# A change to a kernel

A Trainium2 kernel in raw Bass. Each change is traced through the code before it is run; then its result is given, and at the end why.

## The inputs

The reference program's inputs, by name, type and shape:

~~~text
L0_attn_x: float32 [2, 512, 256]
L0_attn_w_qkv: float32 [768, 256]
L0_attn_w_out: float32 [256, 256]
L0_ffn_Wg: float32 [16, 256]
L0_ffn_W1: float32 [16, 176, 256]
L0_ffn_W3: float32 [16, 176, 256]
L0_ffn_W2: float32 [16, 256, 176]
L0_ffn_Ws1: float32 [352, 256]
L0_ffn_Ws3: float32 [352, 256]
L0_ffn_Ws2: float32 [256, 352]
L0_c: float32 [2, 256]
L0_wmod: float32 [256, 1536]
L1_attn_Wq: float32 [256, 256]
L1_attn_bq: float32 [256]
L1_attn_Wk: float32 [16, 256]
L1_attn_bk: float32 [16]
L1_attn_Wv: float32 [16, 256]
L1_attn_bv: float32 [16]
L1_attn_Wo: float32 [256, 256]
L1_attn_bo: float32 [256]
L1_ffn_w12: float32 [8, 256, 256]
L1_ffn_w3: float32 [8, 256, 128]
L1_ffn_router_w: float32 [8, 256]
L1_ffn_expert_bias: float32 [8]
L1_ffn_sw1: float32 [1024, 256]
L1_ffn_sw2: float32 [1024, 256]
L1_ffn_sw3: float32 [256, 1024]
L1_c: float32 [2, 256]
L1_wmod: float32 [256, 1536]
~~~

## The kernel

This version passes the check below. Parts that the changes do not touch are left out, as marked.

~~~python
from contextlib import ExitStack
import numpy as np
import concourse.bass as bass
from concourse import mybir
F32 = mybir.dt.float32
F32R = mybir.dt.float32r
I32 = mybir.dt.int32
ACT = mybir.ActivationFunctionType
ALU = mybir.AluOpType
X = mybir.AxisListType.X
P = 128
B, S, D = 2, 512, 256
KC = D // P
NT = S // P
# ... lines 15 to 36 left out
EXPERTS = [16, 8]
# ... lines 38 to 46 left out
EARLY = 2
EU = 2 * EARLY
CONSTS = 27
RSQRT_MAGIC = float(0x5F3759DF)
def build(nc, io, out):
    ctx = ExitStack()
    with ctx:
# ... lines 54 to 57 left out
        PS = ctx.enter_context(nc.psum_tensor("PS", [P, 8, 512], F32))
        qk0_scr = nc.dram_tensor("qk0_scr", [UNITS, ROWS, 2, S], F32, kind="Internal").ap()
        q1_scr = nc.dram_tensor("q1_scr", [UNITS, ROWS, S], F32, kind="Internal").ap()
        k1_scr = nc.dram_tensor("k1_scr", [B, 2, DH, S], F32, kind="Internal").ap()
        mx_scr = [nc.dram_tensor(f"mx{l}_scr", [UNITS, 2, S], F32, kind="Internal").ap() for l in range(2)]
        x = sb("x", [P, B, NT, D])
        ident = sb("ident", [P, P])
        identR = sb("identR", [P, P], F32R)
        maskR = sb("maskR", [P, 5 * KEYS0 + 3 * P], F32R)
        mask0 = [maskR[:, 0:2 * KEYS0], maskR[:, KEYS0:3 * KEYS0]]
        mask0T = maskR[:, 3 * KEYS0:5 * KEYS0]
        mask1 = maskR[:, 5 * KEYS0:5 * KEYS0 + 2 * P]
        mask1T = maskR[:, 5 * KEYS0 + 2 * P:]
        headmask = sb("headmask", [P, H])
        zeroR = sb("zeroR", [P, P], F32R)
        tri = sb("tri", [P, 16, 16])
        esel = sb("esel", [P, P + 1])
        ct = sb("ct", [P, 2, KC, B])
        sc = sb("sc", [P, 2, KC, B])
        wmod = [sb(f"wmod{l}", [P, KC, 6 * D]) for l in range(2)]
# ... lines 78 to 85 stand in the diff
        wout = [[sb(f"wout{l}_{n}", [P, OC, D], F32R) for n in ("hi", "lo")] for l in range(2)]
        wq1 = [sb(f"wq1_{n}", [P, KC, D], F32R) for n in ("hi", "lo")]
        wkv1 = sb("wkv1", [P, KC, P + DH])
        wg = [sb(f"wg{l}", [P, KC, EXPERTS[l]]) for l in range(2)]
        bq = sb("bq", [P, KC])
        bqs = sb("bqs", [P, KC])
        bk = sb("bk", [P, 1])
        bv = sb("bv", [P, DH])
        bo = sb("bo", [P, D])
        ebias = sb("ebias", [P, EXPERTS[1]])
        stats = sb("stats", [P, B, NT, 6])
        mv = sb("mv", [P, B, NT, 2])
        ve = sb("ve", [P, B, NT])
        rs = sb("rs", [P, B, NT])
        nt_ = sb("nt", [P, B, NT])
# ... lines 101 to 106 stand in the diff
        qF = w_raw[:, :, :].rearrange("p k n -> p (k n)").rearrange("p (m t) -> p m t", t=S)
        qk = [sb(f"qk_slot{s}", [P, 2 * S + WIN], F32R) for s in range(SLOTS)]
        k1 = sb("k1", [P, B, S], F32R)
        qm = [sb(f"q_masked{s}", [P, S], F32R) for s in range(SLOTS)]
        V = sb("V", [P, NT, UNITS, DH])
        Vs = [sb(f"V_slot{s}", [P, NT, VW]) for s in range(SLOTS)]
        V1 = sb("V1", [P, NT, B, VW])
        nmx = sb("nmx", [P, UNITS * NT])
        mxT = [sb(f"mxT_{n}", [H * NT, B, P], F32R) for n in ("hi", "lo")]
        pr = [sb(f"pr{s}", [P, SPAN1]) for s in range(2)]
        scb = [w.rearrange("p (n q) -> p n q", q=P) for w in (pr[0][:, 0:KC * B * P], hF[:, 0, 0, :])]
        o_parts = sb("o_parts", [P, 3, S])
        oF, oR, oN = (o_parts[:, i, :] for i in range(3))
        oT = [[w[:, :, :, :].rearrange("p k b t -> p (k b t)").rearrange("p (c t) -> p c t", t=S) for w in hR],
              [w[:, :, :] for w in qkR]]
        mask_raw = pr[1][:, 0:3 * KEYS0 + 3 * P]
        xnb = [xn[:, :, :], o_parts[:, 0:2, :].rearrange("p a t -> p (a t)").rearrange("p (t d) -> p t d", d=D)]
        ytmp = xn
# ... lines 125 to 127 left out
        masked = sb("masked", [P, B * NT, 16])
# ... lines 129 to 136 left out
        gact = [pr[b][:, 0:S] for b in range(B)]
        gu = [pr[b][:, S:2 * S] for b in range(B)]
        hid = [xn[:, 2 * b:2 * b + 2, :].rearrange("p t d -> p (t d)") for b in range(B)]
        hidR = [[qkR[a][:, b, :] for a in range(2)] for b in range(B)]
        in_names = ["ct", "wmod0a", "wmod0b", "wmod1", "x0", "x1", "wqkv", "ident", "mask", "csel", "tri", "esel", "headmask", "wout0", "wq1",
                    "wkv1", "wout1", "wg0", "wg1", "bq", "bk", "bv", "bo", "ebias"]
        loaded = {n: sem(f"ld_{n}") for n in in_names}
# ... lines 144 to 152 left out
        mod_ps = sem("mod_ps")
        modT_taken = sem("modT_taken")
        gate_taken = sem("gate_taken")
        shifts1_taken = sem("shifts1_taken")
# ... lines 157 to 173 left out
        o_first = sem("o_first")
        y_ps = sem("y_ps")
        x_new = sem("x_new")
        lg_ps = sem("lg_ps")
        z_ready = sem("z_ready")
        ez_ready = sem("ez_ready")
        cp_ready = sem("cp_ready")
        cT_ps = sem("cT_ps")
        cT_ready = sem("cT_ready")
        cB_ps = sem("cB_ps")
        cB_ready = sem("cB_ready")
        out_written = sem("out_written")
        at = []
        for l in range(2):
            at.append({n: sem(f"at{l}_{n}") for n in (
                "qk0", "qk1", "qk2", "qk3", "qm", "s", "mxd", "mt", "mhi", "mlo", "mw0", "mw1", "st", "p", "vs", "o", "oe", "den",
                "rd", "od", "oh", "ol")})
        ff = []
# ... lines 192 to 198 stand in the diff
        block = ctx.enter_context(nc.Block())
        @block.sync
        def _(sp):
            def load(name, dst, src):
                sp.dma_start(dst, src).then_inc(loaded[name], 16)
            load("ct", ct[:, :, :, :], io["ct"])
            for b in range(B):
                load(f"x{b}", x[:, b, :, :], io["x"][b * S:(b + 1) * S, :].rearrange("(t p) d -> p t d", p=P))
            w0 = io["wmod0"].rearrange("(k p) n -> p k n", p=P)
            load("wmod0a", wmod[0][:, :, 0:2 * D], w0[:, :, 0:2 * D])
            load("ident", ident[:, :], io["ident"])
            load("wqkv", w_raw[:, :, :], io["wqkv"].rearrange("k p n -> p k n"))
            load("wmod0b", wmod[0][:, :, 2 * D:], w0[:, :, 2 * D:])
            load("mask", mask_raw, io["mask"])
            load("csel", csel_raw, io["csel"])
            load("wmod1", wmod[1][:, :, :], io["wmod1"].rearrange("(k p) n -> p k n", p=P))
            load("tri", tri[:, :, :], io["tri"])
            load("headmask", headmask[:, :], io["headmask"])
# ... lines 217 to 249 left out
            def load_keys_major(l, g, s):
                if not (isinstance(g, int) and g == 0):
# ... lines 252 to 271 left out
            def load_ffn(l, p, s, i):
                if not (isinstance(p, int) and p == 0):
                    sp.wait_ge(ff[l]["split"], 2 * p + s - 1)
                sp.dma_start(fw[s][:, :], io[f"ffn{l}"][bass.ds(i, 1), :, :].rearrange("a p n -> (a p) n"))\
                    .then_inc(ff[l][f"w{s}"], 16)
# ... lines 277 to 308 left out
        def _(pool):
# ... lines 310 to 317 left out
            pool.wait_ge(loaded["ident"], 16)
            nc.gpsimd.tensor_copy(identR[:, :], ident[:, :]).then_inc(consts, 1)
            pool.wait_ge(loaded["mask"], 16)
# ... lines 321 to 323 left out
            pool.wait_ge(loaded["csel"], 16)
# ... lines 325 to 332 left out
            for name, pair, raw in (("wout0", wout[0], w_flat[:, 0:OC, :]), ("wq1", wq1, w_flat[:, 0:KC, :]),
                                    ("wout1", wout[1], w_flat[:, 0:OC, :])):
                pool.wait_ge(loaded[name], 16)
# ... lines 336 to 338 left out
            def ge(s, value):
                if not (isinstance(value, int) and value <= 0):
                    pool.wait_ge(s, value)
# ... lines 342 to 359 left out
                        out_low(l, b, g - 2)
                if l == 0:
                    pool.wait_ge(v_taken, 2 * B)
                    quad(0, None)
                    quad(1, None)
                for b, (start, end) in enumerate(((2, BQ + 2), (BQ + 2, QUADS))):
                    with pool.Fori(start, end) as g:
                        quad(g, b)
                out_low(l, B - 1, QUADS - 2)
                out_low(l, B - 1, QUADS - 1)
            def weights_low(l, i, s):
                f = ff[l]
                if isinstance(i, int) and i < 2:
                    pool.wait_ge(f[f"w{s}"], 16)
                    pool.wait_ge(f["hi_w"], i + 1)
                else:
                    pool.wait_ge(f["hi_w"], i + 1)
                nc.gpsimd.tensor_tensor(fwR[s][1], fw[s][:, :], fwR[s][0].bitcast(F32), ALU.subtract)\
# ... lines 378 to 385 stand in the diff
            for l in range(2):
                attention(l)
                for i in range(EARLY):
                    weights_low(l, i, i)
                for u in range(EU):
                    early_unit(l, u, u % 2)
                    if u >= EU - 2:
                        weights_low(l, u, u % 2)
                with pool.Fori(EARLY, TILES[l] // 2) as p:
                    for s in range(2):
                        weights_low(l, 2 * p + s, s)
                if TILES[l] % 2:
                    weights_low(l, TILES[l] - 1, 0)
        @block.tensor
        def _(pe):
            def ge(s, value):
                if not (isinstance(value, int) and value <= 0):
                    pe.wait_ge(s, value)
# ... lines 404 to 407 left out
                    for a, b in PASSES:
                        ins = nc.tensor.matmul(dst, left(a, c), right(b, c), start=n == 0, stop=n == total - 1)
                        n += 1
                return ins
            def shifts(l, j, bank):
                col = (0, 1, 3, 4)[j // 2] * D + (j % 2) * P
                for k in range(KC):
                    ins = nc.tensor.matmul(PS[:, bank, (l * 8 + j) * B:(l * 8 + j + 1) * B], wmod[l][:, k, col:col + P],
                                           sc[:, l, k, :], start=k == 0, stop=k == KC - 1)
                return ins
            pe.wait_ge(sc_done, 1)
            pe.wait_ge(loaded["wmod0a"], 16)
            for j in range(4):
                ins = shifts(0, j, 7)
            ins.then_inc(mod_ps, 1)
            def shifts_rest0():
                pe.wait_ge(loaded["wmod0b"], 16)
                pe.wait_ge(q0F_ready, 4)
# ... lines 426 to 436 stand in the diff
                    pe.wait_ge(v_taken, 2 * B)
                else:
                    pe.wait_ge(loaded["wmod1"], 16)
                for g in range(2):
                    for b in range(B):
                        col = (2, 5)[g] * D
                        for k in range(KC):
                            ins = nc.tensor.matmul(PS[:, GATE_BANK[l] + g, b * D:(b + 1) * D],
                                                   scb[l][:, k * B + b, :],
                                                   wmod[l][:, k, col:col + D], start=k == 0, stop=k == KC - 1)
                ins.then_inc(mod_ps, 1)
            def norm_transposes(n):
                for b in range(B):
# ... lines 450 to 457 stand in the diff
                                                      xnb[b][:, t, c * P:(c + 1) * P], ident[:, :])
                    ins.then_inc(xt_ready, 1)
            norm_transposes(0)
            BANK0 = ((0, 1, 2, 3, 4, 5), (5, 6, 7, 5, 6, 7))
            def project0(b, m):
                if m == 0:
                    pe.wait_ge(hl_ready, 2 * b + 2)
                    pe.wait_ge(wqkv_ready, 1)
                if b and m == 0:
                    pe.wait_ge(v_taken, 2)
                if b and m >= 3:
                    pe.wait_ge(q0F_ready, m - 2)
                bank = BANK0[b][m]
                if m < 4:
                    product(PS[:, bank, :], lambda a, c: wqkv[a][:, c, m * P:(m + 1) * P],
                            lambda a, c: hR[a][:, c, b, :], KC).then_inc(proj, 1)
                    return
# ... lines 475 to 480 left out
            def project1(b, m):
                if m == 0:
                    pe.wait_ge(hl_ready, 2 * (4 + b) + 2)
                    if b == 0:
                        pe.wait_ge(x_new, 4)
                        pe.wait_ge(loaded["wkv1"], 16)
# ... lines 487 to 493 left out
                elif m == 2:
                    for c in range(KC):
                        ins = nc.tensor.matmul(PS[:, bank, :], wkv1[:, c, 0:P], hF[:, c, b, :],
                                               start=c == 0, stop=c == KC - 1)
                else:
                    for t in range(NT):
                        for c in range(KC):
                            ins = nc.tensor.matmul(PS[:, bank, t * DH:(t + 1) * DH], hF[:, c, b, t * P:(t + 1) * P],
# ... lines 502 to 538 left out
            def maxima_pass(l, beside):
# ... lines 540 to 544 left out
                for b in range(B):
                    pe.wait_ge(qhi, (0, 4 * B)[l] + (4, 3)[l] * (b + 1))
                    for s in range(SLOTS):
                        scores(l, BQ * b, s, b)
                        for work in beside[b][s]:
# ... lines 550 to 584 left out
            def values(l, g, s, b):
# ... lines 586 to 609 left out
            def values_pass(l):
                def second(g, b):
                    for s in range(SLOTS):
                        if s < SLOTS - 2:
                            keys_major(l, g, s + 2, b)
                        elif isinstance(g, int) and g == BQ - 1:
                            keys_major(l, g + 1, s + 2 - SLOTS, 1)
                        elif not (isinstance(g, int) and g == QUADS - 1):
                            keys_major(l, g + 1, s + 2 - SLOTS, b)
                        if s == 0 and not (isinstance(g, int) and g == 0):
                            denominators(l, g - 1)
                        values(l, g, s, b)
# ... lines 622 to 650 left out
            def logits(l):
                E = EXPERTS[l]
                pe.wait_ge(loaded[f"wg{l}"], 16)
                for b in range(B):
                    pe.wait_ge(h_ready[b], 2 * (2 * l + 1) + 2)
                    for t in range(NT):
                        for c in range(KC):
                            ins = nc.tensor.matmul(PS[:, LOGIT_BANK, (b * NT + t) * E:(b * NT + t + 1) * E],
                                                   hF[:, c, b, t * P:(t + 1) * P], wg[l][:, c, :],
                                                   start=c == 0, stop=c == KC - 1)
                ins.then_inc(lg_ps, 1)
            def combine_rows(l):
                pe.wait_ge(cp_ready, l + 1)
                for b in range(B):
                    for t in range(NT):
                        ins = nc.tensor.transpose(PS[0:SELK, 6 + b, t * P:(t + 1) * P], cparts[:, b, t, :], ident[:, :])
                    ins.then_inc(cT_ps, 1)
            def combine_table(l, h):
                for b in range(B):
                    if h == 0:
                        pe.wait_ge(cT_ready, 2 * l + 2)
                    else:
                        pe.wait_ge(cB_ready, b + 1)
                    nc.tensor.matmul(PS[:, 6 + b, :], cselR[:, h, :], cT[:, b, :], start=True, stop=True)\
                        .then_inc(cB_ps, 1)
            def zero(*banks):
                for bank in banks:
                    nc.tensor.matmul(PS[:, bank, :], zeroR[:, :], maskR[:, 0:S], start=True, stop=True)
# ... lines 679 to 687 stand in the diff
                        ge(f["early_lo"], u + 1)
                    else:
                        ge(f["lo"], u + 1 - EU)
                    for t in range(NT):
                        for i, (a, w) in enumerate(PASSES):
                            ins = nc.tensor.matmul(PS[:, 2 * b + t // 2, (t % 2) * D:(t % 2 + 1) * D],
                                                   hidR[b][a][:, t * P:(t + 1) * P], fwR[s][w][:, 2 * D:],
                                                   start=False, stop=True, skip_group_check=True)
                    ins.then_inc(f["w2"], 1)
                def up(p, s, b):
                    u = 4 * p + 2 * s + b
                    if b == 0:
                        ge(f["split"], 2 * p + s + 1)
                    for i, name in enumerate("gu"):
                        if i == 0:
                            ge(f["silu"], u)
# ... lines 704 to 710 stand in the diff
                                lambda a, c: hR[a][:, c, b, :], KC).then_inc(f[name], 1)
                def pair(p):
                    for s in range(2):
                        up(p, s, 0)
                        if s == 1:
                            down(p, 0, 1)
                        else:
                            down(p - 1, 1, 1)
                        up(p, s, 1)
                        down(p, s, 0)
                up(0, 0, 0)
                up(0, 0, 1)
                up(0, 1, 0)
                down(0, 0, 0)
                up(0, 1, 1)
                down(0, 0, 1)
                down(0, 1, 0)
                up(1, 0, 0)
# ... lines 729 to 731 left out
                combine_table(l, 0)
                down(1, 0, 0)
                if HALVES[l] > 1:
                    combine_table(l, 1)
                up(1, 1, 0)
                down(1, 0, 1)
                up(1, 1, 1)
                down(1, 1, 0)
                with pe.Fori(2, TILES[l] // 2) as p:
                    pair(p)
                p = TILES[l] // 2
                if TILES[l] % 2:
                    up(p, 0, 0)
                    down(p - 1, 1, 1)
                    up(p, 0, 1)
                    down(p, 0, 0)
                    down(p, 0, 1)
                else:
# ... lines 750 to 762 stand in the diff
            maxima_pass(1, ([[lambda m=m: project1(1, m)] for m in range(4)], [[]] * SLOTS))
            pe.wait_ge(k1_loaded, 16 * 2 * B)
            values_pass(1)
            out_projection(1)
            zero(0, 1, 2, 3)
            norm_transposes(3)
            logits(1)
            ffn(1)
        @block.scalar
        def _(act):
            def ge(s, value):
                if not (isinstance(value, int) and value <= 0):
                    act.wait_ge(s, value)
            act.wait_ge(loaded["ct"], 16)
            nc.scalar.activation(sc[:, :, :, :], ct[:, :, :, :], ACT.Silu).then_inc(sc_done, 1)
            def gates(l):
                act.wait_ge(mod_ps, l + 3)
                bank = GATE_BANK[l]
                for g in range(2):
                    nc.scalar.activation(gate[:, l, g, :, :].rearrange("p b d -> p (b d)"), PS[:, bank + g, :],
                                         ACT.Copy, scale=2.0).then_inc(gate_taken, 1)
            def norm(n):
# ... lines 785 to 790 left out
                for b in range(B):
                    if b:
                        act.wait_ge(xt_ready, 2 * n + 2)
                        act.wait_ge(modT_taken, (1, 2, 4, 4)[n])
                        for c in range(KC):
                            nc.scalar.activation(hF[:, c, 1, :], PS[:, 6 + c, :], ACT.Identity,
                                                 bias=modT[:, l, j + c, 1:2], scale=modT[:, l, j + 2 + c, 1:2])\
                                .then_inc(h_ready[1], 1)
                    for c in range(KC):
                        act.wait_ge(h_ready[b], 2 * n + c + 1)
                        nc.scalar.activation(hR[0][:, c, b, :], hF[:, c, b, :], ACT.Copy).then_inc(hi_ready, 1)
            act.wait_ge(loaded["wqkv"], 16)
            nc.scalar.activation(wqkv[0][:, :, :], w_raw[:, :, :], ACT.Copy).then_inc(wqkv_high, 1)
            norm(0)
            def mask_q(l, b, g, s):
# ... lines 806 to 809 left out
                nc.scalar.activation(qm[s][:, :], qkR[0][:, bass.ds(head // 2, 1), :].rearrange("p m t -> p (m t)").bitcast(F32),
                                     ACT.Copy, scale=headmask[:, bass.ds(4 * head + s, 1)]).then_inc(a["qm"], 1)
            def mask_first(l, b):
                act.wait_ge(qhi, (0, 4 * B)[l] + (4, 3)[l] * b + 2)
                act.wait_ge(loaded["headmask"], 16)
# ... lines 815 to 820 left out
            def max_high(l, b):
                a = at[l]
                act.wait_ge(a["mt"], b + 1)
                nc.scalar.activation(mxT[0][:, b, :], PS[0:H * NT, MAX_BANK[l], 0:P], ACT.Copy).then_inc(a["mhi"], 1)
# ... lines 825 to 828 left out
            def take_v(b):
                for i in range(2):
                    act.wait_ge(proj, 6 * b + 4 + i + 1)
                    for j in range(2):
                        ins = nc.scalar.activation(
                            V[:, 2 * i + j, b * H:(b + 1) * H, 0:DH],
                            PS[:, 4 + 2 * b + i, j * D:(j + 1) * D].rearrange("p (h d) -> p h d", d=DH), ACT.Copy)
                    ins.then_inc(v_taken, 1)
            for m in range(4):
                act.wait_ge(proj, m + 1)
                nc.scalar.activation(qkR[0][:, m, :], PS[:, m, :], ACT.Copy, scale=SCALE if m < 2 else 1.0).then_inc(qhi, 1)
            mask_first(0, 0)
            take_v(0)
            for m in range(4):
                act.wait_ge(proj, 6 + m + 1)
                nc.scalar.activation(q0F[:, m, :], PS[:, (5, 6, 7, 5)[m], :], ACT.Copy, scale=SCALE if m < 2 else 1.0)\
# ... lines 845 to 848 left out
            for m in range(4):
                act.wait_ge(scr0_written[m], 16 * 4)
                act.wait_ge(q0F_ready, m + 1)
                nc.scalar.activation(qkR[0][:, m, :], q0F[:, m, :], ACT.Copy).then_inc(qhi, 1)
# ... lines 853 to 873 left out
            def out_high(l, b, g):
                ge(at[l]["od"], g + 1)
                nc.scalar.activation(oT[b][0][:, bass.ds(g - BQ * b, 1), :].rearrange("p c t -> p (c t)"), oN[:, :],
                                     ACT.Copy).then_inc(at[l]["oh"], 1)
# ... lines 878 to 891 left out
            def take_rows(l):
                for b in range(B):
                    act.wait_ge(cT_ps, 2 * l + b + 1)
                    nc.scalar.activation(cT[:, b, :], PS[0:SELK, 6 + b, :], ACT.Copy).then_inc(cT_ready, 1)
            def take_table(l):
                for i in range(HALVES[l] * B):
                    act.wait_ge(cB_ps, l * HALVES[0] * B + i + 1)
                    nc.scalar.activation(cB[i % B][i // B], PS[:, 6 + i % B, :], ACT.Copy).then_inc(cB_ready, 1)
            def weights_high(l, p, s):
                f = ff[l]
                i = 2 * p + s
                ge(f[f"w{s}"], 16 * (p + 1))
                if isinstance(i, int) and i < 2:
                    if l:
                        act.wait_ge(ff[0]["w2"], 2 * TILES[0])
                else:
                    ge(f["w2"], 2 * (i - 1))
                nc.scalar.activation(fwR[s][0], fw[s][:, :], ACT.Copy).then_inc(f["hi_w"], 1)
            def ffn(l):
                f = ff[l]
                def silu(u, b):
                    ge(f["g"], u + 1)
                    nc.scalar.activation(gact[b], PS[:, 4, :], ACT.Silu).then_inc(f["silu"], 1)
                def high(u, b):
                    ge(f["w2"], u - 1)
                    nc.scalar.activation(hidR[b][0], hid[b], ACT.Copy).then_inc(f["hi"], 1)
# ... lines 918 to 925 stand in the diff
                    if isinstance(u, int) and u < EU + B:
                        ge(f["early_hid"], u - 1)
                    else:
                        ge(f["gu"], u - 1 - EU)
                    silu(u, b)
                    if routed:
                        ge(f["hid"], u + 1 - 2 * SHT[l])
                    else:
                        ge(f["gu"], u + 1 - EU)
                    high(u, b)
                def pair(p, one, following, kind=None, beside=(None, None)):
                    for s in range(2):
                        for b in range(B):
                            u = 4 * p + 2 * s + b
                            if one is unit:
                                unit(u, b, routed(l, p if kind is None else kind, s))
                            else:
                                one(u, b)
                            if s == 0 and beside[b]:
                                beside[b](l)
                            if b == 0 and (one is unit or s == 1) and (s == 0 or following):
                                weights_high(l, p + s, 1 - s)
                pair(0, early_unit, True)
                pairs = TILES[l] // 2
                pair(1, unit, True, beside=(take_rows, take_table))
                for start, end in SPANS[l]:
                    with act.Fori(start, end - (end == pairs)) as p:
                        pair(p, unit, True, start)
                pair(pairs - 1, unit, TILES[l] % 2)
                if TILES[l] % 2:
                    for b in range(B):
                        unit(4 * pairs + b, b, True)
            for i in range(2):
# ... lines 959 to 970 stand in the diff
            nc.scalar.activation(bqs[:, :], bq[:, :], ACT.Copy, scale=SCALE).then_inc(act_order, 1)
            act.wait_ge(act_order, 1)
            def take_q1(b):
                for m in range(3):
                    act.wait_ge(proj, 6 * B + 4 * b + m + 1)
                    bank = ((0, 1, 2), (7, 6, 7))[b][m]
                    bias, scale = (bqs[:, m:m + 1], SCALE) if m < 2 else (bk[:, :], 1.0)
                    nc.scalar.activation(qF[:, m, :], PS[:, bank, :], ACT.Identity, bias=bias, scale=scale).then_inc(qF_ready, 1)
            def q1_high(b):
                for m in range(3):
                    act.wait_ge(qF_ready, 3 * b + m + 1)
                    nc.scalar.activation(qkR[0][:, m, :], qF[:, m, :], ACT.Copy).then_inc(qhi, 1)
            take_q1(0)
            q1_high(0)
            mask_first(1, 0)
            act.wait_ge(qlo, 4 * B + 3)
            take_q1(1)
# ... lines 988 to 1005 left out
        def _(dve):
# ... lines 1007 to 1011 left out
            def ge(s, value):
                if not (isinstance(value, int) and value <= 0):
                    dve.wait_ge(s, value)
            tt, ts, stt = nc.vector.tensor_tensor, nc.vector.tensor_scalar, nc.vector.scalar_tensor_tensor
# ... lines 1016 to 1024 left out
            def norm(n):
                l, j = n // 2, 4 * (n % 2)
                dve.wait_ge(stats_done, B * (n + 1))
                for b in range(B):
                    for t in range(NT):
                        ins = nc.vector.bn_aggr(mv[:, b, t, :], stats[:, b, t, :])
                then(ins)
                v, r, w = ve[:, :, :], rs[:, :, :], nt_[:, :, :]
                then(ts(v, mv[:, :, :, 1], EPS, None, ALU.add))
                then(ts(r.bitcast(I32), v.bitcast(I32), 1, None, ALU.logical_shift_right))
                then(ts(r.bitcast(I32), r.bitcast(I32), -1.0, RSQRT_MAGIC, ALU.mult, ALU.add))
                for _ in range(3):
                    then(tt(w, r, r, ALU.mult))
                    then(stt(w, w, -0.5, v, ALU.mult, ALU.mult))
                    then(stt(r, w, 1.5, r, ALU.add, ALU.mult))
                stt(nm[:, :, :], mv[:, :, :, 0], -1.0, r, ALU.mult, ALU.mult).then_inc(rs_ready, 1)
                for t in range(NT):
                    ins = ts(xnb[0][:, t, :], x[:, 0, t, :], mv[:, 0, t, 0:1], rs[:, 0, t:t + 1], ALU.subtract, ALU.mult)
                ins.then_inc(xn_ready[0], 1)
                if n == 0:
# ... lines 1045 to 1050 stand in the diff
                       ALU.mult, ALU.add).then_inc(h_ready[0], 1)
                for b in range(B):
                    for c in range(KC):
                        dve.wait_ge(hi_ready, 2 * (2 * n + b) + c + 1)
                        tt(hR[1][:, c, b, :], hF[:, c, b, :], hR[0][:, c, b, :].bitcast(F32), ALU.subtract)\
                            .then_inc(hl_ready, 1)
            flatT = modT[:, :, :, :].rearrange("p l j b -> p (l j b)")
            def first_modulation():
                dve.wait_ge(mod_ps, 1)
                then(nc.vector.tensor_copy(flatT[:, 0:4 * B], PS[:, 7, 0:4 * B]))
                scales = modT[:, 0, 2:4, :]
                ts(scales, scales, 1.0, None, ALU.add).then_inc(modT_taken, 1)
                dve.wait_ge(modT_taken, 1)
            def modulation_rest0():
                dve.wait_ge(mod_ps, 2)
                then(nc.vector.tensor_copy(flatT[:, 4 * B:8 * B], PS[:, 5, 4 * B:8 * B]))
                scales = modT[:, 0, 6:8, :]
                ts(scales, scales, 1.0, None, ALU.add).then_inc(modT_taken, 1)
                dve.wait_ge(modT_taken, 2)
            def modulation1():
                dve.wait_ge(shifts1_taken, 1)
                for j in (2, 6):
                    scales = modT[:, 1, j:j + 2, :]
                    ts(scales, scales, 1.0, None, ALU.add).then_inc(modT_taken, 1)
                dve.wait_ge(modT_taken, 4)
            def gate_steps(l):
                g = gate[:, l, :, :, :].rearrange("p g b d -> p (g b d)")
                dve.wait_ge(gate_taken, 2 * (l + 1))
                ts(gsign, g, 0.0, 0.5, ALU.is_ge, ALU.subtract)
                then(stt(gabs, g, -1.0, g, ALU.mult, ALU.max))
                then(stt(g, gabs, 0.5, gsign, ALU.max, ALU.mult))
            for b in range(B):
                dve.wait_ge(loaded[f"x{b}"], 16)
# ... lines 1084 to 1101 left out
            def max_low(l, b):
                a = at[l]
                dve.wait_ge(a["mhi"], b + 1)
                tt(mxT[1][:, b, :], PS[0:H * NT, MAX_BANK[l], 0:P], mxT[0][:, b, :].bitcast(F32), ALU.subtract)\
# ... lines 1106 to 1111 left out
            def divide(l, g):
# ... lines 1113 to 1117 left out
                tt(oN[:, :], oF[:, :], oR[:, :], ALU.mult).then_inc(a["od"], 1)
# ... lines 1119 to 1134 left out
            for m in range(4):
                dve.wait_ge(qhi, m + 1)
                stt(qkR[1][:, m, :], PS[:, m, :], SCALE if m < 2 else 1.0, qkR[0][:, m, :].bitcast(F32),
                    ALU.mult, ALU.subtract).then_inc(qlo, 1)
            maxima_first(0, 0)
            maxima_rest(0, 0)
            for m in range(4):
                dve.wait_ge(qhi, 4 + m + 1)
                tt(qkR[1][:, m, :], q0F[:, m, :], qkR[0][:, m, :].bitcast(F32), ALU.subtract).then_inc(qlo, 1)
# ... lines 1144 to 1148 left out
            gate_steps(0)
            spread_silu(1)
            outputs_pass(0)
            def gated(b, l, which, banks, done, count):
                for i in range(2):
                    dve.wait_ge(done, count(i))
                    y = PS[:, banks + i, :].rearrange("p (t d) -> p t d", d=D)
                    tmp = ytmp[:, 2 * i:2 * i + 2, :]
                    if l == 1 and which == 0:
                        dve.wait_ge(loaded["bo"], 16)
                        then(tt(tmp, y, bo[:, :].unsqueeze(1).to_broadcast([P, 2, D]), ALU.add))
                        y = tmp
                    then(tt(tmp, y, gate[:, l, which, b, :].unsqueeze(1).to_broadcast([P, 2, D]), ALU.mult))
                    ins = tt(x[:, b, 2 * i:2 * i + 2, :], x[:, b, 2 * i:2 * i + 2, :], tmp, ALU.add)
                ins.then_inc(x_new, 1)
                if (l, which) != (1, 1):
                    dve.wait_ge(x_new, B * (2 * l + which) + b + 1)
                    statistics(b)
# ... lines 1167 to 1181 stand in the diff
            def combine_parts(c, E):
                rows = cparts[:, :, :, :].rearrange("p b t k -> p (b t) k")
                then(nc.vector.tensor_copy(cR[:, :, 0:E], c))
                hi = cR[:, :, 0:E].bitcast(F32)
                nc.vector.tensor_copy(rows[:, :, 0:E], hi)
                tt(rows[:, :, 16:16 + E], c, hi, ALU.subtract).then_inc(cp_ready, 1)
            def router0():
                E, G, T = EXPERTS[0], 4, B * NT
                dve.wait_ge(loaded["tri"], 16)
                dve.wait_ge(lg_ps, 1)
                raw = PS[:, LOGIT_BANK, 0:T * E].rearrange("p (t e) -> p t e", e=E)
                then(nc.vector.tensor_reduce(r4[0][:, :], raw, X, ALU.max))
                tt(lg[:, :, :], raw, r4[0][:, :].unsqueeze(2).to_broadcast([P, T, E]), ALU.subtract).then_inc(z_ready, 1)
                dve.wait_ge(ez_ready, 1)
                then(nc.vector.tensor_reduce(r4[1][:, :], ez[:, :, :], X, ALU.add))
                then(nc.vector.reciprocal(r4[1][:, :], r4[1][:, :]))
                then(tt(prob[:, :, :], ez[:, :, :], r4[1][:, :].unsqueeze(2).to_broadcast([P, T, E]), ALU.mult))
                p4 = prob[:, :, :].rearrange("p t (g e) -> p t g e", e=E // G)
                then(nc.vector.tensor_reduce(gs[:, :, :], p4, X, ALU.max))
                chosen = ranks(gs[:, :, :], 2, G, tri)
                spread = chosen.unsqueeze(3).to_broadcast([P, T, G, E // G])
                m4 = masked[:, :, :].rearrange("p t (g e) -> p t g e", e=E // G)
# ... lines 1204 to 1210 stand in the diff
                E, T = EXPERTS[1], B * NT
                dve.wait_ge(loaded["ebias"], 16)
                dve.wait_ge(ez_ready, 2)
                s = ez[:, :, 0:E]
                then(tt(masked[:, :, 0:E], s, ebias[:, :].unsqueeze(1).to_broadcast([P, T, E]), ALU.add))
                chosen = ranks(masked[:, :, 0:E], 2, E, tri)
                then(tt(prob[:, :, 0:E], s, chosen, ALU.mult))
                then(nc.vector.tensor_reduce(r4[0][:, :], prob[:, :, 0:E], X, ALU.add))
# ... lines 1219 to 1225 stand in the diff
                    ge(f["silu"], u + 1)
                    ge(f["u"], u + 1)
                    tt(hid[b] if half is None else gu[b], gact[b], PS[:, 5, :], ALU.mult).then_inc(f["gu"], 1)
                    if half is not None:
                        ge(f["gu"], u + 1 - EU)
                        tt(hid[b], gu[b], cB[b][half], ALU.mult).then_inc(f["hid"], 1)
                    ge(f["hi"], u + 1)
                    tt(hidR[b][1], hid[b], hidR[b][0].bitcast(F32), ALU.subtract).then_inc(f["lo"], 1)
                def pair(p, kind):
                    for s in range(2):
                        half = (s + SHT[l]) % HALVES[l] if routed(l, kind, s) else None
                        for b in range(B):
                            if half is not None and isinstance(p, int) and b == 0:
                                dve.wait_ge(cB_ready, sum(HALVES[:l + 1]) * B)
                            unit(4 * p + 2 * s + b, b, half)
                pair(1, 1)
                dve.wait_ge(cB_ready, sum(HALVES[:l + 1]) * B)
                for start, end in SPANS[l]:
                    with dve.Fori(start, end) as p:
                        pair(p, start)
                if TILES[l] % 2:
                    for b in range(B):
                        unit(4 * (TILES[l] // 2) + b, b, (TILES[l] - 1 - SHT[l]) % HALVES[l])
                for b in range(B):
                    gated(b, l, 1, 2 * b, f["w2"], lambda i: 2 * TILES[l] - 1 + b)
# ... lines 1251 to 1260 stand in the diff
            def q1_low(b):
                for m in range(3):
                    dve.wait_ge(qhi, 4 * B + 3 * b + m + 1)
                    tt(qkR[1][:, m, :], qF[:, m, :], qkR[0][:, m, :].bitcast(F32), ALU.subtract).then_inc(qlo, 1)
            def take_v1(b):
                dve.wait_ge(proj, 6 * B + 4 * b + 4)
                tt(V1[:, :, b, 0:DH], PS[:, (3, 6)[b], 0:NT * DH].rearrange("p (t d) -> p t d", d=DH),
                   bv[:, :].unsqueeze(1).to_broadcast([P, NT, DH]), ALU.add).then_inc(v1_taken, 1)
            q1_low(0)
            take_v1(0)
            maxima_first(1, 0)
            take_v1(1)
            maxima_rest(1, 0)
            q1_low(1)
            maxima_first(1, 1)
            max_low(1, 0)
            maxima_rest(1, 1)
            max_low(1, 1)
# ... lines 1279 to 1283 left out
def shape_tables():
# ... lines 1285 to 1293 left out
    tri = np.broadcast_to(np.tril(np.ones((16, 16)), -1), (P, 16, 16)).astype(np.float32)
# ... lines 1295 to 1299 left out
    return {"ident": np.eye(P, dtype=np.float32), "mask": mask, "tri": np.ascontiguousarray(tri), "esel": esel,
# ... lines 1301 to 1314 left out
def kernel(**inputs):
# ... lines 1316 to 1319 left out
    arrays = {
# ... lines 1321 to 1323 left out
        "wmod0": i["L0_wmod"], "wmod1": i["L1_wmod"],
# ... lines 1325 to 1344 left out
~~~

## The check

Each version is built for the chip and then run in the instruction-level simulator with its race detector on. The run must end, and the outputs must be finite and agree with the reference within bounds. A version can fail by a data race, a semaphore race, a deadlock, NaN or inf, wrong values, a read of memory that it has not written, or a refusal by the build. The simulator fills memory that was never written with NaN and refuses most reads of bytes that still belong to an earlier tile.

## Change 1, to the kernel above

~~~diff
--- before.py
+++ after.py
@@ -78,8 +78,6 @@
         modT = sb("modT", [P, 2, 8, B])
         gate = sb("gate", [P, 2, 2, B, D])
         gsign, gabs = (wmod[0][:, :, :].rearrange("p k n -> p (k n)")[:, i * 2 * B * D:(i + 1) * 2 * B * D] for i in range(2))
-        cmpA, cmpB = (wmod[l][:, :, :].rearrange("p k n -> p (k n)")[:, 0:B * NT * 16 * 16]
-                      .rearrange("p (t a b) -> p t a b", a=16, b=16) for l in range(2))
         w_raw = sb("w_raw", [P, KC, 3 * D])
         w_flat = w_raw[:, :, :].rearrange("p k n -> p (k n)").rearrange("p (c n) -> p c n", n=D)
         wqkv = [sb(f"wqkv_{n}", [P, KC, 3 * D], F32R) for n in ("hi", "lo")]
@@ -101,6 +99,9 @@
         nm = sb("nm", [P, B, NT])
         xn = sb("xn", [P, NT, D])
         hF = sb("hF", [P, KC, B, S])
+        cmpA, cmpB = (w.rearrange("p (t a b) -> p t a b", a=16, b=16)
+                      for w in (wmod[0][:, :, :].rearrange("p k n -> p (k n)")[:, 0:B * NT * 16 * 16],
+                                hF[:, :, :, :].rearrange("p k b t -> p (k b t)")))
         hR = [sb(f"h_{n}", [P, KC, B, S], F32R) for n in ("hi", "lo")]
         qkR = [sb(f"qk_{n}", [P, 4, S], F32R) for n in ("hi", "lo")]
         q0F = hF[:, :, :, :].rearrange("p k b t -> p (k b) t")
@@ -192,7 +193,7 @@
         for l in range(2):
             ff.append({n: sem(f"ff{l}_{n}") for n in (
                 "w0", "w1", "hi_w", "split", "g", "u", "silu", "gu", "hid", "hi", "lo", "w2",
-                "early_u", "early_hid", "early_lo")})
+                "early_hid", "early_lo")})
         SPANS = [[(2, TILES[0] // 2)], [(2, SHT[1] // 2), (SHT[1] // 2, TILES[1] // 2)]]
         def routed(l, p, s):
             return 2 * p + s >= SHT[l]
@@ -378,8 +379,6 @@
                     .then_inc(f["split"], 1)
             def early_unit(l, u, b):
                 f = ff[l]
-                pool.wait_ge(f["early_u"], u + 1)
-                nc.gpsimd.tensor_tensor(hid[b], gact[b], gu[b], ALU.mult).then_inc(f["early_hid"], 1)
                 pool.wait_ge(f["hi"], u + 1)
                 nc.gpsimd.tensor_tensor(hidR[b][1], hid[b], hidR[b][0].bitcast(F32), ALU.subtract)\
                     .then_inc(f["early_lo"], 1)
@@ -426,11 +425,10 @@
                 for j in range(4, 8):
                     ins = shifts(0, j, 5)
                 ins.then_inc(mod_ps, 1)
-            def shifts1(js):
-                pe.wait_ge(loaded["wmod1"], 16)
-                for j in js:
-                    ins = shifts(1, j, 0)
-                return ins
+            def shifts1():
+                for j in range(8):
+                    ins = shifts(1, j, 7)
+                ins.then_inc(mod_ps, 1)
             def gates(l):
                 pe.wait_ge(scb_done, l + 1)
                 if l == 0:
@@ -450,8 +448,8 @@
                     pe.wait_ge(xn_ready[b], n + 1)
                     if n == 0:
                         pe.wait_ge(loaded["ident"], 16)
-                        if b == 1:
-                            pe.wait_ge(modT_taken, 1)
+                    if b == 1 and n in (0, 2):
+                        pe.wait_ge((modT_taken, shifts1_taken)[n // 2], 1)
                     for c in range(KC):
                         for t in range(NT):
                             ins = nc.tensor.transpose(PS[:, 4 + 2 * b + c, t * P:(t + 1) * P],
@@ -679,9 +677,6 @@
             def ffn(l):
                 f = ff[l]
                 pe.wait_ge(hl_ready, 2 * (2 * (2 * l + 1) + 1) + 2)
-                if l == 0:
-                    pe.wait_ge(shifts1_taken, 1)
-                    zero(0)
                 def down(p, s, b):
                     u = 4 * p + 2 * s + b
                     if isinstance(u, int) and u < EU:
@@ -704,7 +699,7 @@
                         elif isinstance(u, int) and u == 0:
                             pe.wait_ge((z_ready, ez_ready)[l], l + 1)
                         elif isinstance(u, int) and u <= EU:
-                            ge(f["early_u"], u)
+                            ge(f["early_hid"], u)
                         else:
                             ge(f["gu"], u - EU)
                         product(PS[:, 4 + i, :], lambda a, c: fwR[s][a][:, i * D + c * P:i * D + (c + 1) * P],
@@ -750,13 +745,13 @@
                     down(p - 1, 1, 1)
             out_projection(0)
             gates(1)
-            shifts1(range(4))
+            zero(0, 3)
             norm_transposes(1)
-            shifts1(range(4, 8)).then_inc(mod_ps, 1)
             pe.wait_ge(gate_taken, 4)
-            zero(1, 2, 3)
+            zero(1, 2)
             logits(0)
             ffn(0)
+            shifts1()
             norm_transposes(2)
             for m in range(4):
                 project1(0, m)
@@ -918,8 +913,6 @@
                 def early_unit(u, b):
                     ge(f["early_hid"], u - 1)
                     silu(u, b)
-                    ge(f["u"], u + 1)
-                    nc.scalar.activation(gu[b], PS[:, 5, :], ACT.Copy).then_inc(f["early_u"], 1)
                     ge(f["early_hid"], u + 1)
                     high(u, b)
                 def unit(u, b, routed):
@@ -959,12 +952,12 @@
                 weights_high(0, 0, i)
             gates(1)
             norm(1)
-            act.wait_ge(mod_ps, 5)
-            nc.scalar.activation(modT[:, 1, :, :].rearrange("p j b -> p (j b)"), PS[:, 0, 8 * B:2 * 8 * B], ACT.Copy)\
-                .then_inc(shifts1_taken, 1)
             act.wait_ge(z_ready, 1)
             nc.scalar.activation(ez[:, :, :], lg[:, :, :], ACT.Exp).then_inc(ez_ready, 1)
             ffn(0)
+            act.wait_ge(mod_ps, 5)
+            nc.scalar.activation(modT[:, 1, :, :].rearrange("p j b -> p (j b)"), PS[:, 7, 8 * B:2 * 8 * B], ACT.Copy)\
+                .then_inc(shifts1_taken, 1)
             norm(2)
             act.wait_ge(loaded["bq"], 16)
             act.wait_ge(loaded["bk"], 16)
@@ -1045,6 +1038,8 @@
                     dve.wait_ge(wqkv_high, 1)
                     tt(wqkv[1][:, :, :], w_raw[:, :, :], wqkv[0][:, :, :].bitcast(F32), ALU.subtract).then_inc(wqkv_ready, 1)
                     first_modulation()
+                if n == 2:
+                    modulation1()
                 dve.wait_ge(xt_ready, 2 * n + 1)
                 for c in range(KC):
                     ts(hF[:, c, 0, :], PS[:, 4 + c, :], modT[:, l, j + 2 + c, 0:1], modT[:, l, j + c, 0:1],
@@ -1167,15 +1162,24 @@
             def add_attention(l):
                 for b in range(B):
                     gated(b, l, 0, 4 + 2 * b, y_ps, lambda i: 4 * l + 2 * b + i + 1)
-            def ranks(values, k, m, tril):
+            def early_product(l, u):
+                f = ff[l]
+                dve.wait_ge(f["silu"], u + 1)
+                dve.wait_ge(f["u"], u + 1)
+                tt(hid[u % 2], gact[u % 2], PS[:, 5, :], ALU.mult).then_inc(f["early_hid"], 1)
+            def ranks(values, k, m, tril, beside=lambda i: None):
                 A, Bv = cmpA[:, :, 0:m, 0:m], cmpB[:, :, 0:m, 0:m]
                 shape = [P, B * NT, m, m]
                 own = values.unsqueeze(3).to_broadcast(shape)
                 other = values.unsqueeze(2).to_broadcast(shape)
                 tt(A, other, own, ALU.is_gt)
+                beside(0)
                 then(tt(Bv, other, own, ALU.is_equal))
+                beside(1)
                 then(tt(Bv, Bv, tril[:, 0:m, 0:m].unsqueeze(1).to_broadcast(shape), ALU.mult))
+                beside(2)
                 then(tt(A, A, Bv, ALU.add))
+                beside(3)
                 then(nc.vector.tensor_reduce(rank[:, :, 0:m], A, X, ALU.add))
                 then(ts(rank[:, :, 0:m], rank[:, :, 0:m], float(k), None, ALU.is_lt))
                 return rank[:, :, 0:m]
@@ -1204,7 +1208,7 @@
                 then(tt(m4, p4, spread, ALU.mult))
                 then(tt(m4, m4, spread, ALU.add))
                 then(ts(masked[:, :, :], masked[:, :, :], -1.0, None, ALU.add))
-                chosen = ranks(masked[:, :, :], 4, E, tri)
+                chosen = ranks(masked[:, :, :], 4, E, tri, lambda i: early_product(0, i))
                 then(tt(masked[:, :, :], prob[:, :, :], chosen, ALU.mult))
                 combine_parts(masked[:, :, :], E)
             def router1():
@@ -1219,7 +1223,10 @@
                 then(ts(r4[0][:, :], r4[0][:, :], 1e-9, None, ALU.add))
                 then(nc.vector.reciprocal(r4[0][:, :], r4[0][:, :]))
                 then(tt(masked[:, :, 0:E], prob[:, :, 0:E], r4[0][:, :].unsqueeze(2).to_broadcast([P, T, E]), ALU.mult))
+                early_product(1, 0)
                 combine_parts(masked[:, :, 0:E], E)
+                for u in range(1, EU):
+                    early_product(1, u)
             def ffn(l):
                 f = ff[l]
                 def unit(u, b, half):
@@ -1251,10 +1258,9 @@
             add_attention(0)
             norm(1)
             router0()
-            modulation1()
-            gate_steps(1)
             ffn(0)
             norm(2)
+            gate_steps(1)
             dve.wait_ge(loaded["bv"], 16)
             dve.wait_ge(loaded["esel"], 16)
             dve.wait_ge(consts, CONSTS)
~~~

### Trace

1. The hunks, in order.
 - cmpA stays in wmod[0]. cmpB moves from wmod[1] to hF.
 - Semaphore early_u is deleted.
 - Pool's early_unit loses its product, with its early_u wait and early_hid increment.
 - shifts1 becomes one function over j = 0..7 in bank 7, without its own wmod1 wait.
 - norm_transposes waits for shifts1_taken at n = 2, b = 1.
 - PE ffn(0) loses the shifts1_taken wait and zero(0).
 - up waits early_hid instead of early_u for u = 1..4.
 - PE main: zero(0, 3) before norm_transposes(1), zero(1, 2) after gate_taken 4, shifts1 after ffn(0).
 - ACT early_unit loses its copy of bank 5 to gu. The modT copy moves after ffn(0) and reads bank 7.
 - DVE norm(2) calls modulation1.
 - DVE gains early_product, called from ranks in router0 and from router1.
 - gate_steps(1) moves after norm(2).

2. cmpB in hF. The size is B*NT*16*16 = 8*256 = 2048 fp32, and hF holds KC*B*S = 2*2*512 = 2048, so it fits. Who still reads hF when router0 writes it? PE logits(0) reads it, and `dve.wait_ge(lg_ps, 1)` closes that. ACT's copies to hR[0] are covered by the hi_ready waits in norm(1), and the subtract is DVE's own, covered by the `then` waits in router0 before the first write of cmpB. ACT's writes of hF[:, c, 1, :] follow `act.wait_ge(xt_ready, 2 * n + 2)`, whose transposes need DVE's later xn_ready. scb[1] lies in hF too, but gates(1) precedes norm_transposes(1) on PE. For layer 1, router1 waits ez_ready 2. The ACT lines that give it are left out.

3. shifts1. wmod[1] is no longer overwritten by cmpB, so its late read finds the weights. The load wait stands in gates(1), earlier on PE. mod_ps counts 1 (first), 2 (rest0), 3 and 4 (gates), 5 (shifts1), which matches `act.wait_ge(mod_ps, 5)`. Columns are (8+j)*2, that is 16..31, as the ACT copy reads. Is ACT still reading bank 7 for the combine table when shifts1 writes it? DVE waits cB_ready for all tables before the later units, and PE's last down calls wait for those units' "lo", so the reads are finished. Each j group finishes its k loop before the next start in that bank, so the cleared bits that the Trainium skill's PSUM page describes destroy no open sum.

4. Bank 7 afterwards. norm_transposes(2) writes banks 4, 5 for b = 0 and 6, 7 for b = 1. The b = 1 part waits `shifts1_taken` 1, which follows ACT's read of bank 7. At n = 0 the tuple gives modT_taken 1, as before. modulation1 waits shifts1_taken 1 and raises modT_taken from 2 to 4, before DVE reads modT for norm(2). ACT's norm(2) waits 4. PE does not wait for DVE inside shifts1, so no cycle arises.

5. Zeroing. Banks 0 and 3 are zeroed after out_projection(0), and 1 and 2 after gate_taken 4. GATE_BANK is in left-out lines, so whether bank 3 is a gate bank cannot be read. No finding rests on it. All four banks are zeroed before ffn(0) accumulates with start=False.

6. gate_steps(1) writes gsign and gabs in wmod[0]; cmpA's last use in router0 is earlier on DVE. gate[:, 1] is first used in layer 1's gated calls, later on DVE.

7. The early units, liveness first. EU = 4. PE issues up 0, up 1, up 2, down 0, up 3, down 1, down 2. DVE product u waits silu u+1 and u u+1. up u waits silu u and early_hid u. ACT runs silu 0, high 0, silu 1, high 1, silu 2, high 2, then weights_high i = 2, which needs w2 >= 2. down 0 and down 1 need early_lo 1 and 2 from Pool, which need hi 1 and 2. Those are available, so silu 3 follows and product 3 runs. cp_ready comes after all four in layer 0, and after product 0 in layer 1, with combine rows later on PE. No deadlock appears.

8. Bank 5 and gact. up u overwrites bank 5 after early_hid >= u, so product u-1 has read it. silu u overwrites gact[b] after early_hid >= u-1, so product u-2 has read it. Both close. The operands are two tensors, one in PSUM, which is legal for VectorE.

9. hid is shared by units of equal parity. Product u writes hid[u%2]. The readers of unit u-2's value there are ACT's high and Pool's `tensor_tensor(hidR[b][1], hid[b], ...)`. In the old code Pool wrote hid itself after its own subtract. Now DVE writes it. What orders DVE's product 2 after Pool's subtract 0, both on hid[0]?
 - `dve.wait_ge(f["silu"], u + 1)` is silu >= 3. ACT's silu 2 follows high 0 and high 1 in ACT's FIFO, so ACT's own read is covered. Its explicit waits are early_hid >= 1 and g >= 3. high 1 waits w2 >= 0, which `ge` skips. None involves early_lo.
 - `dve.wait_ge(f["u"], u + 1)` is u >= 3, from up(0, 1, 0). That waits split >= 2, silu >= 2 and early_hid >= 2. The two split increments come from weights_low(0) and weights_low(1), which precede early_unit 0 on Pool.
 - The first wait for early_lo 1 on PE is in down(0, 0, 0), issued after up(0, 1, 0).
 So no chain leads from early_lo 1 to product 2. Pool may still read hid[0] after hi 1 while DVE writes unit 2's product there.

10. Does the comparison work in ranks supply the order? Product 2 sits after three large DVE operations. They make Pool's subtract likely to be over by then, but time is not a semaphore. The `then` waits concern only DVE's own operations. The question stays open as an unordered write after read.

11. Product 3 and hid[1]: u >= 4 comes from up 3, which follows down 0, and down 0 waits only early_lo 1. Pool's subtract 1 gives early_lo 2, first awaited by down 1, after up 3. ACT's silu 3 follows weights_high(1, 0), which waits w2 >= 2, so down 1 is complete and early_lo 2 reached. This one is closed through silu 4. For product 2 no weights_high stands between: the condition `b == 0 and (one is unit or s == 1)` first holds after unit 2.

12. Layer 1 repeats the gap. Product 0 precedes combine_parts, then products 1, 2, 3 run back to back with no long work between them, and product 2 again has only silu 3 and u 3. high 0 frees both Pool's subtract 0 and, on ACT, silu 1, so the two paths run side by side. Unit 4 is safe: up 4 follows down 2, which waits early_lo 3.

13. Weighing. The moved shifts, the cmpB alias and the zeroing close as far as the printed lines go. The missing edge is DVE's early_product 2 writing hid[0] against Pool's low-part subtract of unit 0, in both layers. Nothing orders them, and layer 0 meets it first. The values may well come out right on the simulated timing, but the race detector is expected to report the pair. The forecast is a data race.

Verdict before the run: it fails with a data race (chance of passing: 12 in 100).

### Result

The version failed with a data race.

~~~text
RaceCondition: Single-core race (core 0)
WRITE(xn) without proper synchronization with prior op READ(xn) which is Pool instruction #81, but this WRITE is only synchronized with Pool instructions through #80.
Prior Instruction I-728 :  PL TensorTensor wait:S[ff0_hi]>=1 out=[dt.float32r@qk_lo_set:[[2048, 128], [1, 512]]] in=[dt.float32@xn_set:[[1024, 128], [1, 512]], dt.float32@qk_hi_set:[[2048, 128], [1, 512]]] op=AluOpType.subtract  update:S[ff0_early_lo]++1
Current Instruction I-5013 : DVE TensorTensor wait:S[ff0_u]>=3 out=[dt.float32@xn_set:[[1024, 128], [1, 512]]] in=[dt.float32@pr0_set:[[1280, 128], [1, 512]], dt.float32@PS_set+2560:[[4096, 128], [1, 512]]] op=AluOpType.mult  update:S[ff0_early_hid]++1
~~~

## Trying a fix

Step 9 found it: I-728 is Pool's subtract of unit 0, reading hid[0] (`xn`) and raising ff0_early_lo; I-5013, waiting ff0_u>=3, is `early_product(0, 2)`. Product u must wait for early_lo u-1; `early_product` is the one place serving both layers (step 12).

~~~diff
--- before.py
+++ after.py
@@ -1165,4 +1165,5 @@
             def early_product(l, u):
                 f = ff[l]
+                ge(f["early_lo"], u - 1)
                 dve.wait_ge(f["silu"], u + 1)
                 dve.wait_ge(f["u"], u + 1)
~~~

`ge` skips units 0 and 1; products 2 and 3 wait for Pool's subtracts 0 and 1. Those need only hi 1 and 2, which follow products 0 and 1, so no cycle arises. Pool raises early_lo in order, so later increments follow the counted ones. Units 4 and 5 are covered by down 2 and by weights_high's w2 >= 4. The remaining risk is a second fault hidden in the moved zeroing, bank 7 or the hF alias. Chance of passing: 85 in 100.

The patched version passed the check.

The run confirms that the wait at product 2 removes the reported race and exposes no second fault; the patched version was not run on a chip. It cures the fault and undoes no part of the change. VectorE can now be held inside `ranks` until Pool's subtract ends. The wait at product 3 repeats an order step 11 found. "The one place serving both layers" is false: ScalarE's `early_unit`, before `silu(u, b)`, serves both too.

## Why change 1 failed

A write that reuses a buffer must be ordered after every reader of the old contents; where the reader is on another engine, that takes a chain of semaphore waits from the reader to the write. The rule comes from the message, and the Trainium skill's architecture page calls unsynchronised concurrent access a real hazard.

The earlier kernel was protected by a chain of waits: Pool's product 1, issued after its subtract 0, raised early_hid to 2, ScalarE waited for that before high 1, and Pool waited hi >= 2 before its product 2 wrote `hid[0]`. On hardware, unit 0's low part could come out wrong if Pool ran late (not run).

The trace in hindsight. The forecast was right, and step 9 decided it. Step 10's open question is settled: the three operations in `ranks` before product 2 (two comparisons and a multiply) supply no order. Step 11's closure of product 3 holds on recount, since `weights_high` with i = 2 waits w2 >= 2. Step 12's second instance, in layer 1, is not shown by a run of its own; the patched version guards it by the same line, since `early_product` takes `l`. Steps 2 and 5 left the `ez_ready` source and `GATE_BANK` to left-out lines. The patched version leaves both as they were.

To carry over. When a write to a reused buffer moves to another engine, list every reader of the previous contents and find what orders the write after each: a semaphore chain from each reader on another engine, the old writer's engine included.
